# A change to a kernel

A Trainium2 kernel in raw Bass. Each change is traced through the code before it is run; then its result is given, and at the end why.

## The inputs

From the reference program:

~~~python
kernel_name = 'mk_gnn_preln_d2_gnn_r8_703ef8'
~~~

The reference program's inputs, by name, type and shape:

~~~text
x: float32 [6250, 256]
src: int32 [106250]
dst: int32 [106250]
edge_weight: float32 [106250]
L0_gnn_ln6_g: float32 [256]
L0_gnn_ln6_b: float32 [256]
L0_gnn_W6: float32 [256, 256]
L0_gnn_b6: float32 [256]
L0_gnn_ln7_g: float32 [256]
L0_gnn_ln7_b: float32 [256]
L0_gnn_W7: float32 [256, 256]
L0_gnn_b7: float32 [256]
L0_gnn_Wp: float32 [256, 256]
L0_gnn_bp: float32 [256]
L1_gnn_gat_W: float32 [256, 256]
L1_gnn_att_src: float32 [4, 64]
L1_gnn_att_dst: float32 [4, 64]
L1_gnn_gat_bias: float32 [256]
L1_gnn_prelu1_a: float32 [256]
L1_gnn_Wq: float32 [256, 256]
L1_gnn_bq: float32 [256]
L1_gnn_Wk: float32 [256, 256]
L1_gnn_bk: float32 [256]
L1_gnn_Wv: float32 [256, 256]
L1_gnn_bv: float32 [256]
L1_gnn_Wskip: float32 [256, 256]
L1_gnn_bskip: float32 [256]
L1_gnn_prelu2_a: float32 [256]
~~~

## The kernel

This version passes the check below. Parts that the changes do not touch are left out, as marked.

~~~python
from contextlib import ExitStack
import concourse.bass as bass
# ... lines 3 to 8 stand in the diff
N = 6250
E = 106250
D = 256
H = 4
HC = D // H
U = 8
GE = U * P
NG = -(-E // GE)
NC = NG * U
NT = -(-N // P)
# ... lines 19 to 21 left out
RW = D + 1
AGW = 264
UW = 16
GW = UW * P
# ... lines 26 to 36 stand in the diff
class Shared:
    pass
class Tally:
    def __init__(self, eng, sem):
        self.eng, self.sem, self.base, self.k = eng, sem, 0, 0
    def at(self, base):
        self.base, self.k = base, 0
    def chain(self, ins):
        self.k += 1
        ins.then_inc(self.sem, 1)
# ... lines 47 to 52 left out
def semaphores(nc, c, tag):
# ... lines 54 to 57 left out
    def sem(name):
        sems.append(nc.alloc_semaphore(tag + name))
        return sems[-1]
    c.callback(release)
    return sem
def hold(m, eng):
    eng.sem_inc(m.held[str(eng.engine)], 1)
# ... lines 65 to 71 left out
def prepare(nc, m, a):
    TB = 4
    NTB = NGW // TB
    A = 8
    B = P // A
    LB = 7
    NLB = NT // LB
    HG = NGW // 2
    assert NTB * TB == NGW and NLB * LB == NT and HG * 2 == NGW
    with ExitStack() as c:
        sb = lambda n, s, d=F32: c.enter_context(nc.sbuf_tensor("in_" + n, s, d))
        sem = semaphores(nc, c, "in_")
        pt = c.enter_context(nc.psum_tensor("in_ps", [P, 4, 512], F32))
        psW = c.enter_context(nc.psum_tensor("in_psW", [TB * A, 2, 512], F32))
        psX, psD = (c.enter_context(nc.psum_tensor("in_" + n, [P, 512], F32)) for n in ("psX", "psD"))
        dstR, loF, hiF = sb("dstR", [P, NC], I32), sb("loF", [P, NC]), sb("hiF", [P, NC])
# ... lines 88 to 92 left out
        st = sb("st", [P, LB, 6])
        degT, posT, disT = (sb(n, [NT, P]) for n in ("degT", "posT", "disT"))
# ... lines 95 to 100 stand in the diff
        mks = sb("mks", [NGW, 3, P + 1])
        d0w, spw, rew = (sb(n, [1, NGW + 1], I32) for n in ("d0w", "spw", "rew"))
        d0wf, rewf = sb("d0wf", [1, NGW + 1]), sb("rewf", [1, NGW + 1])
        inw, exw, zero = (sb(n, [1, NGW]) for n in ("inw", "exw", "zero"))
# ... lines 105 to 109 left out
        s_x = [sem(f"x{j}") for j in range(NLB)]
        s_h0 = [sem(f"h0{j}") for j in range(NLB)]
# ... lines 112 to 121 stand in the diff
        WLOADS = ((m.w6, "W6T"), (m.w7, "W7T"), (m.wp, "WpT"), (gw, "gat_W"), (gwT, "gat_WT"), (att, "att"),
                  (wqT, "WqT"), (wkb, "WkTb"), (m.wv, "Wv"), (m.wsk, "Wskip"))
# ... lines 124 to 126 left out
        def _(pool):
            y = Tally(pool, s_hd)
# ... lines 129 to 134 stand in the diff
                                    base=0, pattern=[[-1, P]], channel_multiplier=1)
            nc.gpsimd.memset(m.eps[:], LN_EPS)
            nc.gpsimd.memset(zrow[:], 0.0).then_inc(s_set, 1)
            nc.gpsimd.memset(acc[:], 0.0).then_inc(s_set, 1)
            pool.wait_ge(s_acc, 1)
            hold(m, pool)
            for k in range(2):
                pool.wait_ge(s_half[k], 16)
                for g in range(k * HG, k * HG + HG):
                    d0, = load_wide(nc, m, pool, g, ("d0",))
                    to = acc[0:1, bass.ds(d0, P)]
                    y.chain(nc.gpsimd.tensor_tensor(to, to, part[0:1, (g % HG) * P:(g % HG) * P + P], ALU.add))
        @block.sync
        def _(sp):
# ... lines 149 to 151 left out
            sp.dma_start(m.wF[:, 0:NC], a["w_cols"]).then_inc(s_ld, 16)
            sp.dma_start(nxtI[:], a["next_cols"]).then_inc(s_ew, 16)
            sp.dma_start(endI[:], a["ends"].rearrange("k g p -> g k p")).then_inc(s_ew, 16)
            for k, n in enumerate(m.ROWS):
                sp.dma_start(m.rows[:, k, :], a[n].partition_broadcast(P)).then_inc(s_w, 16)
            sp.dma_start(m.srcI[:], a["src_cols"]).then_inc(s_w, 16)
            for t_, n in WLOADS:
# ... lines 159 to 166 stand in the diff
                    sp.dma_start(m.wsum.rearrange("(t g a b) -> g a t b", g=TB, a=A, b=B)[gi],
                                 sums[gi * A:gi * A + A, :, gi, :]).then_inc(s_wst, 16)
            sp.wait_ge(s_wst, 16 * TB)
            sp.dma_start(part[:], m.wsum[0:HG * P].rearrange("(a n) -> a n", a=1)).then_inc(s_half[0], 16)
            sp.wait_ge(s_set, 2)
            for t_, n in ((m.t3, AGW), (m.xa, D), (m.t2, D), (m.x1, RW), (m.t4, RW), (m.qk, RW)):
                sp.dma_start(t_[NP - P:NW, :].rearrange("(k p) n -> p k n", p=P), zrow[:, :, 0:n]).then_inc(s_st, 16)
            for t_, n in ((m.t1, D), (m.h0, RW)):
                sp.dma_start(t_[NP:NW, :], zrow[:, 0, 0:n]).then_inc(s_st, 16)
            sp.wait_ge(s_hd, HG)
            sp.dma_start(part[:], m.wsum[HG * P:NGW * P].rearrange("(a n) -> a n", a=1)).then_inc(s_half[1], 16)
            sp.wait_ge(s_hd, NGW)
# ... lines 179 to 184 stand in the diff
                else:
                    sp.wait_ge(s_scd, j - (j + 1) // 2 + 1)
# ... lines 187 to 193 stand in the diff
            dve.wait_ge(s_ld, 16 * 3)
            y.chain(nc.vector.memset(d0w[0:1, 0:1], 0))
            y.chain(nc.vector.memset(d0w[0:1, NGW:NGW + 1], N - 1))
            nc.vector.tensor_copy(d0wf[:], d0w[:]).then_inc(s_d0, 1)
            nc.vector.memset(m.relW[:, NC:NC + UW], -1.0)
            nc.vector.memset(m.wF[:, NC:NC + UW], 0.0)
            y.chain(nc.vector.tensor_copy(loF[:], dstR[:]))
            dve.wait_ge(s_rel, 1)
            grp = lambda t_: t_.rearrange("p (g u) -> p g u", u=UW)
# ... lines 203 to 251 left out
            with dve.If(total > 0):
                with dve.Fori(0, NGW) as g:
                    d0, nwin, xb = load_wide(nc, m, dve, g, ("d0", "nwin", "xb"))
                    hold(m, dve)
                    with dve.If(nwin > 1):
                        with dve.Fori(1, nwin) as i:
# ... lines 258 to 268 left out
                            to = acc[0:1, bass.ds(window_start(nc, d0, i), P)]
# ... lines 270 to 360 left out
        def _(pe):
            pe.wait_ge(s_set, 1)
            pe.wait_ge(s_d0, 1)
            nc.tensor.matmul(pt[:, 3, 0:NGW], m.ones[0:1, :], d0wf[0:1, 0:NGW], start=True, stop=True).then_inc(s_rel, 1)
            for t in range(NTB):
                pe.wait_ge(s_lo, t + 1)
                pe.wait_ge(s_hi, t + 1)
                to = psW[:, t // 8, t % 8 * TB * B:(t % 8 + 1) * TB * B]
                for u in range(UW):
                    last = nc.tensor.matmul(to, hi[:, t % 2, u].rearrange("p g a -> p (g a)"),
                                            lo[:, t % 2, u].rearrange("p g b -> p (g b)"), start=(u == 0), stop=(u == UW - 1))
# ... lines 372 to 377 stand in the diff
            hold(m, pe)
            with pe.If(total > 0):
                with pe.Fori(0, NGW) as g:
                    nwin, xb = load_wide(nc, m, pe, g, ("nwin", "xb"))
                    hold(m, pe)
                    with pe.If(nwin > 1):
                        with pe.Fori(1, nwin) as i:
# ... lines 385 to 410 left out
        def _(act):
# ... lines 412 to 417 left out
            def normalise(j, part_, kind, s_nm, s_nrm):
                act.wait_ge(s_nm, j + 1)
                for i in range(LB):
                    to = h[:, j * LB + i, :]
                    last = nc.scalar.activation(to, to, kind, scale=r[:, part_, i:i + 1], bias=nm[:, part_, i:i + 1])
# ... lines 423 to 426 left out
            def first_half(j):
# ... lines 428 to 433 stand in the diff
            deviation(1, 0, s_var1, s_sd1)
            for j in range(NLB):
                if j + 1 < NLB:
                    first_half(j + 1)
                deviation(j, 1, s_var2, s_sd2)
                if j + 2 < NLB:
# ... lines 440 to 453 left out
def gcn_layer(nc, m, tag, layer):
# ... lines 455 to 460 left out
    with ExitStack() as c:
        sb = lambda n, s, d=F32: c.enter_context(nc.sbuf_tensor(tag + n, s, d))
        sem = semaphores(nc, c, tag)
        psb = lambda n: c.enter_context(nc.psum_tensor(tag + n, [P, 512], F32))
        G = sb("G", [P, NBW, UW, D])
        oh, scol = sb("oh", [P, UW, P]), sb("scol", [P, 1])
        relx, stage = sb("relx", [P, UW]), sb("stage", [P, D])
        wx = sb("wx", [P, UW])
        own, rec, xin = sb("own", [P, D]), sb("rec", [P, RW]), sb("xin", [P, D])
        res, dis = rec[:, 0:D], rec[:, D:RW]
        a, o1r, o2, nb, xb = sb("a", [P, D]), sb("o1", [P, RW]), sb("o2", [P, D]), sb("nb", [P, D]), sb("xb", [P, D])
        o1 = o1r[:, 0:D]
        lt, t3 = sb("lt", [P, 3, D]), sb("t3", [P, AGW])
        st, mv, sd, rd = sb("st", [P, 6]), sb("mv", [P, 2]), sb("sd", [P, 1]), sb("rd", [P, 1])
        ps, psT, psO, psP, psG = (psb(n) for n in ("ps", "psT", "psO", "psP", "psG"))
# ... lines 476 to 530 left out
        def _(dve):
# ... lines 532 to 538 left out
            def node(n, between):
# ... lines 540 to 550 left out
                if layer == 1:
                    y.chain(nc.vector.scalar_tensor_tensor(o1, o1, 0.0, res, ALU.max, ALU.add))
                    nc.vector.tensor_copy(o1r[:, D:RW], dis)
                    src = o1
                else:
# ... lines 556 to 559 left out
                    src = o2[:]
# ... lines 561 to 655 left out
        def _(act):
            def evict(n, r, ready, done):
                act.wait_ge(ready, n + 1)
                hold(m, act)
                nc.scalar.activation(lt[:, r, :], psT[:, 0:D], ACT.Copy).then_inc(done, 1)
# ... lines 661 to 693 left out
def gat_layer(nc, m):
    tag = "g3_"
    LD, ST, NQ = 16, 32, UW // QW
    GL = UW * 16
    SW = HC + 1
    with ExitStack() as c:
        sb = lambda n, s, d=F32: c.enter_context(nc.sbuf_tensor(tag + n, s, d))
        sem = semaphores(nc, c, tag)
        psb = lambda n, s: c.enter_context(nc.psum_tensor(tag + n, s, F32))
        G, Gp = sb("G", [P, NBW, UW, AGW]), sb("Gp", [P, 2, UW, AGW])
        oh, ohT, ohx = sb("oh", [P, 2, UW, P]), sb("ohT", [P, UW, P]), sb("ohx", [P, UW, P])
        relx, relz, scol, stage = sb("relx", [P, UW]), sb("relz", [P, UW]), sb("scol", [P, H]), sb("stage", [P, AGW])
        win, winx, mkr = sb("win", [P, 2, H]), sb("winx", [P, H]), sb("mkr", [H, 2, 3 * (P + 1)])
        L, F, W, M, W2 = (sb(n, [P, H, UW]) for n in ("L", "F", "W", "M", "W2"))
        T, z, mkx = sb("T", [P, 2, H, UW]), sb("z", [P, H, UW + 1]), sb("mkx", [P, 2, H, UW])
        run, In, Lb, Out = sb("run", [H, P + 1]), sb("In", [H, P]), sb("Lb", [H, P + 1]), sb("Out", [H, P])
        pf, rec, e = sb("pf", [1, H]), sb("rec", [P, AGW]), sb("e", [P, 2, H])
        v, v2, t4, lt, q_ = sb("v", [P, D]), sb("v2", [P, D]), sb("t4r", [P, RW]), sb("lt", [P, 2, P]), sb("q", [P, RW])
        mx, ls, m2, ab, sm, rs = (sb(n, [P, H]) for n in ("mx", "ls", "m2", "ab", "sm", "rs"))
        psA, psP, psT, ps, psN, psO, psR = (psb("psA", [P, 512]), psb("psP", [P, 512]), psb("psT", [P, 2, 512]), psb("ps", [P, 512]),
                                            psb("psN", [P, 512]), psb("psO", [P, 512]), psb("psR", [P, 512]))
# ... lines 715 to 809 left out
        def _(dve):
# ... lines 811 to 818 left out
            def extra_hot(k, i, fill):
                nc.vector.tensor_scalar(relz[:], cols(m.relW, k), m.steps[:, bass.ds(i, 1)], None, ALU.subtract).then_inc(s_xch, 1)
                dve.wait_ge(s_xch, fill + 1)
                for u in range(UW):
                    last = nc.vector.tensor_scalar(ohx[:, u, :], m.iota[:], relz[:, u:u + 1], None, ALU.is_equal)
                last.then_inc(s_xoh, 1)
                dve.wait_ge(s_xoh, fill + 1)
                hold(m, dve)
# ... lines 827 to 903 left out
            def body(k, kq, kh, b):
# ... lines 905 to 964 left out
                if logits:
                    dve.wait_ge(s_bt, k + 1)
                    hold(m, dve)
                    edge = m.mkFL[:, bass.ds(k, 1)].rearrange("p a j u -> p (a j) u")
# ... lines 969 to 1009 left out
        def _(pe):
            def turn_quad(src, q, s_to):
                for u in range(q * QW, q * QW + QW):
                    last = nc.tensor.transpose(psT[:, q % 2, (u % QW) * P:(u % QW) * P + P], src[:, u, :], m.ident[:])
                last.then_inc(s_to, 1)
            def turn_hot(k, b, q):
                pe.wait_ge(s_oh, k * NQ + q + 1)
                if q >= 2 or not (isinstance(k, int) and k == 0):
                    pe.wait_ge(s_oT, k * NQ + q - 1)
                hold(m, pe)
                turn_quad(oh[:, b % 2], q, s_T)
# ... lines 1021 to 1041 left out
            def body(k, kq, kh, b):
                logits, agg, lead = parts(k)
# ... lines 1044 to 1067 left out
                if logits:
                    with pe.If(nwin > 1):
                        with pe.Fori(1, nwin) as i:
                            e0 = xb + i - 1
# ... lines 1072 to 1131 left out
        def _(act):
            def evict(to, q, count, s_from, s_to):
                act.wait_ge(s_from, count + q + 1)
                hold(m, act)
                nc.scalar.activation(to[:, q * QW:q * QW + QW, :].rearrange("p u n -> p (u n)"), psT[:, q % 2, :],
                                     ACT.Copy).then_inc(s_to, 1)
# ... lines 1138 to 1156 left out
            def finish(n):
                act.wait_ge(s_red, n + 1)
                hold(m, act)
                nc.scalar.activation(stage[:], ps[:, 0:AGW], ACT.Copy).then_inc(s_ev, 1)
# ... lines 1161 to 1163 left out
            def body(k, kq, kh, b):
                logits, agg, lead = parts(k)
# ... lines 1166 to 1225 left out
def transformer_layer(nc, m):
    tag = "g4_"
    LD, ST, NQ = 32, 16, UW // QW
    GL = QW * 16
    with ExitStack() as c:
        sb = lambda n, s, d=F32: c.enter_context(nc.sbuf_tensor(tag + n, s, d))
        sem = semaphores(nc, c, tag)
        psb = lambda n, s: c.enter_context(nc.psum_tensor(tag + n, s, F32))
        G = sb("G", [P, NBW, UW, RW])
        oh, ohT, ohx = sb("oh", [P, 4, UW, P]), sb("ohT", [P, UW, P]), sb("ohx", [P, UW, P])
# ... lines 1236 to 1258 stand in the diff
        def passes(eng, body):
            for k in range(3):
                body(k, k // NBW, k // 2, k % NBW)
            with eng.Fori(0, (NGW - 4) // NLOOP) as t:
# ... lines 1263 to 1266 left out
        def parts(k):
            if not isinstance(k, int):
                return True, True, True, True
            return k < NGW, 1 <= k <= NGW, k >= 2, k + 1 < NGW
        group = lambda k: min(k, NGW) if isinstance(k, int) else k
        @block.gpsimd
# ... lines 1273 to 1278 stand in the diff
                if g >= NBW:
                    pool.wait_ge(s_ok, g - NBW + 1)
                for u in range(UW):
                    if g >= NBW and u % QW == 0:
                        pool.wait_ge(s_aq, (g - NBW) * NQ + u // QW + 1)
                    pool.indirect_dma_start(G[:, b, u, :], None, m.t4, IOA(ap=m.srcI[:, g * UW + u:g * UW + u + 1],
                                                                           axis=0)).then_inc(s_g[b][u // QW], 16)
        @block.sync
        def _(sp):
# ... lines 1288 to 1290 left out
            def store(n, start):
                sp.wait_ge(s_res, n + 1)
                sp.wait_ge(s_st, n * ST + ST)
                hold(m, sp)
                sp.dma_start(m.out[bass.ds(start, P), :], o[:]).then_inc(s_st, 16)
# ... lines 1296 to 1299 left out
                store(n, before)
# ... lines 1301 to 1306 stand in the diff
                    if agg or chain:
# ... lines 1308 to 1313 stand in the diff
                        hold(m, sp)
                    sp.dma_start(mkr[:, b % 2, :], m.rmask[bass.ds(k * (3 * (P + 1)), 3 * (P + 1))]
# ... lines 1316 to 1318 left out
                    with sp.If(nwin > 1):
                        with sp.Fori(1, nwin) as i:
                            sp.wait_ge(s_xpa, (xb + i - 1) * UW + 1)
                            hold(m, sp)
                            sp.dma_start(winx[:], m.qk[bass.ds(window_start(nc, d0, i), P), :]).then_inc(s_xwin, 16)
                if agg:
# ... lines 1325 to 1328 left out
                    with sp.If(nwin > 1):
                        with sp.Fori(1, nwin) as i:
# ... lines 1331 to 1337 stand in the diff
            store(base, last)
            sp.wait_ge(s_st, (base + 2) * ST)
            hold(m, sp)
        @block.vector
# ... lines 1342 to 1350 stand in the diff
                dve.wait_ge(s_xoh, fill + 1)
                hold(m, dve)
            def dot(b, u, into, counter):
                nc.vector.tensor_tensor_reduce(out=junk[:, u % 2, :], in0=G[:, b, u, :], in1=psA[:, u % 2, 0:RW], scale=1.0, scalar=0.0,
                                               op0=ALU.mult, op1=ALU.add, accum_out=into[:, u:u + 1]).then_inc(counter, 1)
            def node_sum(n):
                dve.wait_ge(s_ev, n + 1)
                hold(m, dve)
                nc.vector.tensor_scalar(rs[:], stage[:, D:RW], 1e-16, None, ALU.add).then_inc(s_sum, 1)
# ... lines 1360 to 1384 left out
            def logits_more(k, b, nwin, xb, xb2):
                hold(m, dve)
                with dve.If(nwin > 1):
# ... lines 1388 to 1394 stand in the diff
                            if u >= 2:
                                dve.wait_ge(s_xpu, e0 * (UW + 1) + u - 1)
                            dot(b, u, Lp, s_xpu)
                        dve.wait_ge(s_xpu, e0 * (UW + 1) + UW)
                        hold(m, dve)
                        nc.vector.tensor_tensor(L[:, b % 2], L[:, b % 2], Lp[:], ALU.add).then_inc(s_xpu, 1)
                        dve.wait_ge(s_xpu, e0 * (UW + 1) + UW + 1)
                        hold(m, dve)
            def aggregate_more(k, nwin, xb, filled):
                hold(m, dve)
                with dve.If(nwin > 1):
# ... lines 1406 to 1412 stand in the diff
                dve.wait_ge(s_mk[r], kh * 16 + 16)
                dve.wait_ge(s_rt, k + 1)
                if not (isinstance(k, int) and k == 0):
                    dve.wait_ge(s_cpy, k)
                hold(m, dve)
                nc.vector.tensor_tensor_scan(run[:, 1:P + 1], mkr[:, r, 0:128], psR[0:1, P:2 * P], run[:, 0:1],
                                             ALU.add, ALU.max).then_inc(s_run, 1)
            def row_backward(r):
                nc.vector.tensor_tensor_scan(Lb[:, 0:P][:, ::-1], mkr[:, r, 129:257][:, ::-1], psR[0:1, 0:P][:, ::-1], -BIG,
                                             ALU.add, ALU.max).then_inc(s_Lb, 1)
# ... lines 1423 to 1455 left out
            def body(k, kq, kh, b):
                logits, chain, agg, lead = parts(k)
# ... lines 1458 to 1461 left out
                nwin2, xb2, n2 = 1, 0, 0
                if agg:
                    nwin2, xb2 = load_pack(nc, m, dve, k - 2)
                    n2 = xb2 + (k - 2)
# ... lines 1466 to 1471 left out
                for u in range(UW):
# ... lines 1473 to 1499 left out
                    if lead and u == 7:
                        dve.wait_ge(s_oh, (k + 1) * NQ)
                        hold(m, dve)
                        nc.vector.tensor_copy(relx[:, r], cols(m.relW, k + 2)).then_inc(s_relx, 1)
# ... lines 1504 to 1508 left out
                    if agg and u == 11:
                        node_halves(n2)
                    if agg and u == 12:
# ... lines 1512 to 1517 stand in the diff
                    logits_more(k, b, nwin, xb, xb2)
                    nc.vector.tensor_tensor_scan(F[:], m.mk01[:, bass.ds(k, 1), 0].rearrange("p a u -> p (a u)"), L[:, r], -BIG,
                                                 ALU.add, ALU.max).then_inc(s_F, 1)
                    dve.wait_ge(s_F, k + 1)
                    hold(m, dve)
                    nc.vector.tensor_tensor_scan(W[:, ::-1], m.mk01[:, bass.ds(k, 1), 1].rearrange("p a u -> p (a u)"), F[:, ::-1], -BIG,
# ... lines 1524 to 1534 stand in the diff
                    last.then_inc(s_oh, 1)
            passes(dve, body)
            base, = load_wide(nc, m, dve, NGW, ("base",))
# ... lines 1538 to 1553 stand in the diff
                hold(m, pe)
                for j, src in enumerate((an, an, own, own)):
                    nc.tensor.transpose(psN[:, j * P:j * P + P], src[:, (j % 2) * P:(j % 2) * P + P], m.ident[:])
                nc.tensor.transpose(psO[0:1, 256:256 + P], an[:, D:RW], m.ident[:]).then_inc(s_turn, 1)
            def node_multiply(n):
                pe.wait_ge(s_lt, n + 1)
# ... lines 1560 to 1567 stand in the diff
                nwin2, xb2, n2 = 1, 0, 0
                if agg:
                    nwin2, xb2 = load_pack(nc, m, pe, k - 2)
                    n2 = xb2 + (k - 2)
# ... lines 1572 to 1591 stand in the diff
                    pe.wait_ge(s_s1, k)
                    hold(m, pe)
                    nc.tensor.transpose(psR[0:1, 0:P], W[:, 0:1], m.ident[:])
                    nc.tensor.transpose(psR[0:1, P:2 * P], W[:, UW - 1:UW], m.ident[:]).then_inc(s_rt, 1)
                def row_back():
                    pe.wait_ge(s_s2, k)
                    hold(m, pe)
                    nc.tensor.transpose(psB[:, 0:1], In[:], m.ident[0:1, 0:1])
                    nc.tensor.transpose(psB[:, 1:2], Out[:], m.ident[0:1, 0:1]).then_inc(s_bt, 1)
                def carry_factor():
                    pe.wait_ge(s_exp, k)
                    hold(m, pe)
                    nc.tensor.matmul(psF, m.ones[0:1, :], p[0:1, r1, UW:UW + 1], start=True, stop=True).then_inc(s_pf, 1)
                if agg:
                    with pe.If(nwin2 < 2):
                        pe.sem_inc(s_ok, 1)
                if logits:
                    pe.wait_ge(s_win[r], kh * 16 + 16)
                    hold(m, pe)
                for s in range(UW):
                    if logits:
# ... lines 1613 to 1626 stand in the diff
                        node_multiply(n2)
                    if chain and s == 12:
                        carry_factor()
                if logits:
# ... lines 1631 to 1645 stand in the diff
                                if u >= 2:
                                    pe.wait_ge(s_xpu, e0 * (UW + 1) + u - 1)
                                    hold(m, pe)
                                nc.tensor.matmul(psA[:, u % 2, 0:RW], ohx[:, u, :], winx[:], start=True, stop=True).then_inc(s_xpa, 1)
                            pe.wait_ge(s_xpu, e0 * (UW + 1) + UW)
                            hold(m, pe)
                if agg:
                    with pe.If(nwin2 > 1):
                        with pe.Fori(1, nwin2) as i:
                            node_turn(n2 + i)
                            node_multiply(n2 + i)
                            pe.wait_ge(s_ev, n2 + i + 1)
# ... lines 1658 to 1690 stand in the diff
                last.then_inc(s_to, 1)
            def weigh_quad(q, b, r):
                weigh(range(q * QW, q * QW + QW), oh[:, b], r, s_gp)
            def body(k, kq, kh, b):
                logits, chain, agg, lead = parts(k)
                b1, r1, r = (b - 1) % 4, (b - 1) % 2, b % 2
                xb2 = 0
                if agg:
# ... lines 1699 to 1711 stand in the diff
                        act.wait_ge(s_pf, k - 2)
                    hold(m, act)
                    nc.scalar.activation(p[:, r1], z[:], ACT.Exp).then_inc(s_exp, 1)
                    act.wait_ge(s_exp, k)
# ... lines 1716 to 1734 stand in the diff
                            act.wait_ge(s_xoh, xb + nwin - 1 + xb2 + i)
                            hold(m, act)
                            weigh(range(UW), ohx, r, s_xop)
# ... lines 1738 to 1748 stand in the diff
def build(nc, a, out):
    with ExitStack() as c:
        sb = lambda n, s, d=F32: c.enter_context(nc.sbuf_tensor(n, s, d))
        m = Shared()
        m.ROWS = ("g6", "c6", "b6", "g7", "c7", "b7", "bp", "gat_bias", "prelu1", "prelu2")
        m.ident, m.ones, m.iota = sb("ident", [P, P]), sb("ones", [P, P]), sb("iota", [P, P])
        m.iotap, m.eps = sb("iotap", [P, 1]), sb("eps", [P, 1])
        m.srcI, m.relW = sb("srcI", [P, NC], I32), sb("relW", [P, NC + UW])
        m.mk01, m.mkFL = sb("mk01", [P, NGW, 2, UW]), sb("mkFL", [P, NGW, 2, UW])
# ... lines 1758 to 1764 stand in the diff
        m.x, m.out = a["x"], out
        m.xa, m.t1, m.t2 = (dram(n, (NW, D)) for n in ("xa", "t1", "t2"))
        m.h0, m.x1 = dram("h0", (NW, RW)), dram("x1", (NW, RW))
# ... lines 1768 to 1773 stand in the diff
            sb = lambda n, s, d=F32: first.enter_context(nc.sbuf_tensor(n, s, d))
            m.lastE, m.wF, m.first = sb("lastE", [P, NC]), sb("wF", [P, NC + UW]), sb("first", [P, NT])
# ... lines 1776 to 1782 left out
def kernel(**inputs):
# ... lines 1784 to 1791 left out
    src = np.concatenate([i["src"], np.zeros(pad, np.int32)])
# ... lines 1793 to 1795 left out
    after = per(dst[2:], UW - 1).copy()
# ... lines 1797 to 1817 left out
    return run(nc, [ins], core_ids=[0]).results[0]["out"][:N]
~~~

## The check

Each version is built for the chip and then run in the instruction-level simulator with its race detector on. The run must end, and the outputs must be finite and agree with the reference within bounds. A version can fail by a data race, a semaphore race, a deadlock, NaN or inf, wrong values, a read of memory that it has not written, or a refusal by the build. The simulator fills memory that was never written with NaN and refuses most reads of bytes that still belong to an earlier tile.

## Change 1, to the kernel above

~~~diff
--- before.py
+++ after.py
@@ -3,6 +3,7 @@
 from concourse import mybir
 F32 = mybir.dt.float32
 I32 = mybir.dt.int32
+I16 = mybir.dt.int16
 ALU = mybir.AluOpType
 ACT = mybir.ActivationFunctionType
 P = 128
@@ -26,11 +27,13 @@
 NGW = NC // UW
 NBW = 4
 QW = 4
+RB = 32
 NLOOP = 8
 LN_EPS = 1e-5
 BIG = 1.0e30
 IOA = bass.IndirectOffsetOnAxis
 TW = 6
+NCH = -(-NC // P)
 TABLE_BITS = (1 << 14) - 1
 TABLE_FITS = "the table is worked out from the group's own destinations"
 WINDOW_FITS = "a group's windows end less than P nodes after the next group's first node"
@@ -95,6 +98,7 @@
         dis = sb("dis", [P, NT])
         relz, wx = sb("relz", [P, UW]), sb("wx", [P, UW])
         ohx = lo[:].rearrange("p r u g b -> p (r u g b)")
+        rr = sb("rr", [P, NCH, P], I16)
         nxtI, nxtF = sb("nxtI", [P, NGW], I32), sb("nxtF", [P, NGW])
         endI, endF = sb("endI", [NGW, 4, P], I32), sb("endF", [NGW, 4, P])
         con, sgl, nex = sb("con", [NGW, P]), sb("sgl", [NGW, P]), sb("nex", [NGW, P])
@@ -112,10 +116,10 @@
         s_half = [sem(f"half{k}") for k in range(2)]
         (s_set, s_ld, s_ew, s_seg, s_w, s_v, s_d0, s_rel, s_rel2, s_lo, s_hi, s_mm, s_sums, s_wst, s_tab, s_xo, s_xm, s_acc,
          s_xq, s_hd, s_ast, s_dg, s_var1, s_sd1, s_nm1, s_nrm1, s_var2, s_sd2, s_nm2, s_nrm2, s_gc, s_sq, s_dis, s_dT, s_dd, s_sca,
-         s_scd, s_st, s_pw, s_col) = (sem(n) for n in (
+         s_scd, s_st, s_pw, s_col, s_ct, s_rr) = (sem(n) for n in (
              "set", "ld", "ew", "seg", "w", "v", "d0", "rel", "rel2", "lo", "hi", "mm", "sums", "wst", "tab", "xo", "xm", "acc",
              "xq", "hd", "ast", "dg", "var1", "sd1", "nm1", "nrm1", "var2", "sd2", "nm2", "nrm2", "gc", "sq", "dis", "dT", "dd", "sca",
-             "scd", "st", "pw", "col"))
+             "scd", "st", "pw", "col", "ct", "rr"))
         block = c.enter_context(nc.Block())
         rows = lambda t_: t_[0:NP, :].rearrange("(t p) n -> p t n", p=P)
         batch = lambda j: slice(j * LB, j * LB + LB)
@@ -129,6 +133,7 @@
             nc.gpsimd.iota(m.iota[:], [[1, P]], base=0, channel_multiplier=0, allow_small_or_imprecise_dtypes=True)
             nc.gpsimd.iota(m.iotap[:], [[1, 1]], base=0, channel_multiplier=1, allow_small_or_imprecise_dtypes=True)
             nc.gpsimd.memset(m.ones[:], 1.0)
+            nc.gpsimd.memset(m.bvs[:], 0.0)
             nc.gpsimd.memset(m.ident[:], 0.0).then_inc(s_set, 1)
             pool.wait_ge(s_set, 1)
             nc.gpsimd.affine_select(out=m.ident[:], in_=m.ident[:], compare_op=ALU.not_equal, fill=1.0,
@@ -159,8 +164,9 @@
                 sp.dma_start(t_[:], a[n].rearrange("(k p) n -> p k n", p=P)).then_inc(s_w, 16)
             with nc.allow_non_contiguous_dma(reason="a column of biases"):
                 sp.dma_start(bqc[:], a["bq"].rearrange("(k p) -> p k", p=P)).then_inc(s_w, 16)
-            for t_, n in ((m.bv, "bv"), (m.bsk, "bskip")):
-                sp.dma_start(t_[:], a[n].rearrange("(a n) -> a n", a=1)).then_inc(s_w, 16)
+            sp.wait_ge(s_set, 1)
+            for r, n in ((0, "bv"), (RB, "bskip")):
+                sp.dma_start(m.bvs[r:r + 1, :], a[n].rearrange("(a n) -> a n", a=1)).then_inc(s_w, 16)
             sp.wait_ge(s_sums, 2)
             with nc.allow_non_contiguous_dma(reason="the blocks of a group's own rows and columns"):
                 for gi in range(TB):
@@ -179,6 +185,10 @@
             sp.dma_start(m.degd.rearrange("(a n) -> a n", a=1), acc[0:1, 0:NP]).then_inc(s_ast, 16)
             sp.wait_ge(s_ast, 16)
             sp.dma_start(degT[:], m.degd.rearrange("(t n) -> t n", n=P)).then_inc(s_dg, 16)
+            sp.wait_ge(s_rr, 1)
+            places = m.relrow.rearrange("(c w e) -> w c e", w=P, e=P)
+            sp.dma_start(places[:, 0:NC // P, :], rr[:, 0:NC // P, :]).then_inc(s_st, 16)
+            sp.dma_start(places[0:NC % P, NC // P, :], rr[0:NC % P, NC // P, :]).then_inc(s_st, 16)
             for j in range(NLB):
                 if j in ON_ACT:
                     sp.wait_ge(s_sca, ON_ACT.index(j) + 1)
@@ -187,7 +197,7 @@
                 sp.dma_start(rows(m.t1)[:, batch(j), :], h[:, batch(j), :]).then_inc(s_st, 16)
             sp.wait_ge(s_seg, 1)
             sp.dma_start(m.rmask.rearrange("(g e) -> g e", e=3 * (P + 1)), mks[:].rearrange("g k e -> g (k e)")).then_inc(s_st, 16)
-            sp.wait_ge(s_st, 16 * (8 + NLB + 1))
+            sp.wait_ge(s_st, 16 * (8 + 2 + NLB + 1))
         @block.vector
         def _(dve):
             y = Tally(dve, s_v)
@@ -372,6 +382,13 @@
                 last.then_inc(s_mm, 1)
             pe.wait_ge(s_d0, 2)
             nc.tensor.matmul(pt[:, 2, 0:NGW], m.ones[0:1, :], rewf[0:1, 0:NGW], start=True, stop=True).then_inc(s_rel2, 1)
+            pe.wait_ge(s_set, 2)
+            for c_ in range(NCH):
+                n_ = min(P, NC - c_ * P)
+                to = psX[0:n_, c_ * P:c_ * P + P] if c_ < 4 else psD[0:n_, (c_ - 3) * P:(c_ - 2) * P]
+                last = nc.tensor.transpose(to, m.relW[:, c_ * P:c_ * P + n_], m.ident[:])
+            last.then_inc(s_ct, 1)
+            pe.wait_ge(s_rr, 1)
             pe.wait_ge(s_tab, 1)
             hold(m, pe)
             total, = load_wide(nc, m, pe, NGW, ("xb",))
@@ -428,6 +445,11 @@
                 normalise(j, 0, ACT.Relu, s_nm1, s_nrm1)
                 act.wait_ge(s_nrm1, j + 1)
                 act.dma_start(rows(m.h0)[:, batch(j), 0:D], h[:, batch(j), :]).then_inc(s_h0[j], 16)
+            act.wait_ge(s_ct, 1)
+            whole, over = NC // P, NC % P
+            nc.scalar.activation(rr[:, 0:4, :].rearrange("p c e -> p (c e)"), psX[:], ACT.Copy)
+            nc.scalar.activation(rr[:, 4:whole, :].rearrange("p c e -> p (c e)"), psD[:, P:(whole - 3) * P], ACT.Copy)
+            nc.scalar.activation(rr[0:over, whole, :], psD[0:over, (whole - 3) * P:(whole - 2) * P], ACT.Copy).then_inc(s_rr, 1)
             act.wait_ge(s_set, 2)
             deviation(0, 0, s_var1, s_sd1)
             first_half(0)
@@ -1236,23 +1258,25 @@
         relx, relz, scol, stage = sb("relx", [P, 2, UW]), sb("relz", [P, UW]), sb("scol", [P, 2]), sb("stage", [P, RW])
         win, winx, junk = sb("win", [P, 2, RW]), sb("winx", [P, RW]), sb("junk", [P, 2, RW])
         mkr = sb("mkr", [1, 2, 3 * (P + 1)])
+        relb = sb("relb", [P, 4, UW * P], I16)
         L, p = sb("L", [P, 2, UW]), sb("p", [P, 2, UW + 1])
         F, W, W2, M, Lp = (sb(n, [P, UW]) for n in ("F", "W", "W2", "M", "Lp"))
         T, z = sb("T", [P, 2, UW]), sb("z", [P, UW + 1])
         run, In, Lb, Out = sb("run", [1, P + 1]), sb("In", [1, P]), sb("Lb", [1, P + 1]), sb("Out", [1, P])
-        own, xa, an, lt, sa = sb("own", [P, D]), sb("xa", [P, D]), sb("an", [P, RW]), sb("lt", [P, 4, P]), sb("sa", [1, P])
+        own, xa, an, lt, sa = sb("own", [P, D]), sb("xa", [P, D]), sb("an", [P, RW]), sb("lt", [P, 4, P]), sb("sa", [RB + 1, P])
         v, o, rs = sb("v", [P, D]), sb("o", [P, D]), sb("rs", [P, 1])
-        psA, psT, ps, psN, psO, psR = (psb("psA", [P, 2, 512]), psb("psT", [P, 2, 512]), psb("ps", [P, 512]),
-                                       psb("psN", [P, 512]), psb("psO", [P, 512]), psb("psR", [P, 512]))
+        psA, ps, psN, psO, psR = (psb("psA", [P, 2, 512]), psb("ps", [P, 2, 512]), psb("psN", [P, 512]),
+                                   psb("psO", [P, 512]), psb("psR", [P, 512]))
         psB, psF = psR[:, 256:258], psR[:, 272:273]
         s_g = [[sem(f"gath{b}{q}") for q in range(NQ)] for b in range(NBW)]
         s_mk = [sem(f"mk{b}") for b in range(2)]
         s_win = [sem(f"win{b}") for b in range(2)]
-        (s_zero, s_relx, s_oh, s_T, s_oT, s_pa, s_pu, s_aq, s_ok, s_agx, s_ev, s_scol, s_pf, s_F, s_s1, s_rt, s_run, s_Lb, s_In,
-         s_s2, s_cpy, s_bt, s_edge, s_W2, s_M, s_z, s_exp, s_gp, s_xch, s_xoh, s_xop, s_xT, s_xoT, s_xpa, s_xpu, s_xwin, s_own,
+        s_rb = [sem(f"rb{b}") for b in range(4)]
+        (s_zero, s_relx, s_oh, s_hT, s_pa, s_pu, s_aq, s_ok, s_agx, s_ev, s_scol, s_pf, s_F, s_s1, s_rt, s_run, s_Lb, s_In,
+         s_s2, s_cpy, s_bt, s_edge, s_W2, s_M, s_z, s_exp, s_gp, s_xch, s_xoh, s_xop, s_xpa, s_xpu, s_xwin, s_own,
          s_sum, s_x1, s_turn, s_lt, s_prod, s_out, s_res, s_st) = (sem(n) for n in (
-             "zero", "relx", "oh", "T", "oT", "pa", "pu", "aq", "ok", "agx", "ev", "scol", "pf", "F", "s1", "rt", "run", "Lb", "In",
-             "s2", "cpy", "bt", "edge", "W2", "M", "z", "exp", "gp", "xch", "xoh", "xop", "xT", "xoT", "xpa", "xpu", "xwin", "own",
+             "zero", "relx", "oh", "hT", "pa", "pu", "aq", "ok", "agx", "ev", "scol", "pf", "F", "s1", "rt", "run", "Lb", "In",
+             "s2", "cpy", "bt", "edge", "W2", "M", "z", "exp", "gp", "xch", "xoh", "xop", "xpa", "xpu", "xwin", "own",
              "sum", "x1", "turn", "lt", "prod", "out", "res", "st"))
         block = c.enter_context(nc.Block())
         cols = lambda t_, k: t_[:, bass.ds(k * UW, UW)]
@@ -1273,6 +1297,10 @@
         def _(pool):
             nc.gpsimd.memset(run[:], -BIG)
             nc.gpsimd.memset(Lb[:], -BIG)
+            nc.gpsimd.memset(sa[:], 0.0).then_inc(s_zero, 1)
+            pool.wait_ge(s_zero, 1)
+            nc.gpsimd.memset(sa[RB:RB + 1, :], 1.0).then_inc(s_zero, 1)
+            pool.wait_ge(s_zero, 2)
             nc.gpsimd.memset(stage[:], 0.0).then_inc(s_zero, 1)
             for g in range(NGW):
                 b = g % NBW
@@ -1301,6 +1329,8 @@
             def window(k, r):
                 d0, = load_wide(nc, m, sp, k, ("d0",))
                 sp.dma_start(win[:, r, :], m.qk[bass.ds(d0, P), :]).then_inc(s_win[r], 16)
+            def places(k, b):
+                sp.dma_start(relb[:, b % 4, :], m.relrow[bass.ds(k * (UW * P), UW * P)].partition_broadcast(P)).then_inc(s_rb[b % 4], 16)
             def body(k, kq, kh, b):
                 logits, chain, agg, lead = parts(k)
                 if lead:
@@ -1308,6 +1338,11 @@
                         sp.wait_ge(s_pa, k * UW)
                         hold(m, sp)
                     window(k + 1, (b + 1) % 2)
+                if lead and not (isinstance(k, int) and k + 2 >= NGW):
+                    if agg:
+                        sp.wait_ge(s_s1, k - 1)
+                        hold(m, sp)
+                    places(k + 2, b + 2)
                 if logits:
                     if agg:
                         sp.wait_ge(s_s2, k - 1)
@@ -1331,7 +1366,9 @@
                             turn(base + i, window_start(nc, d0, i), window_start(nc, d0, i - 1))
             sp.sem_inc(s_xpa, 1)
             sp.sem_inc(s_st, ST)
+            places(0, 0)
             window(0, 0)
+            places(1, 1)
             load(0, 0)
             passes(sp, body)
             base, last = load_wide(nc, m, sp, NGW, ("base", "last"))
@@ -1342,9 +1379,20 @@
         def _(dve):
             def hot(b, u):
                 return nc.vector.tensor_scalar(oh[:, b % 4, u, :], m.iota[:], relx[:, b % 2, u:u + 1], None, ALU.is_equal)
-            def extra_hot(k, i, fill):
+            def turned_hot(b, value, q):
+                dve.wait_ge(s_rb[b % 4], value)
+                hold(m, dve)
+                nc.vector.tensor_scalar(ohT[:, q * QW:q * QW + QW, :].rearrange("p u e -> p (u e)"),
+                                        relb[:, b % 4, q * QW * P:(q + 1) * QW * P], m.iotap[:, 0:1], None,
+                                        ALU.is_equal).then_inc(s_hT, 1)
+            def extra_turned(b, i, fill):
+                nc.vector.tensor_scalar(ohx[:].rearrange("p u e -> p (u e)"), relb[:, b % 4, :], m.steps[:, bass.ds(i, 1)],
+                                        m.iotap[:, 0:1], ALU.subtract, ALU.is_equal).then_inc(s_xoh, 1)
+                dve.wait_ge(s_xoh, fill + 1)
+                hold(m, dve)
+            def extra_hot(k, i, fill, ch):
                 nc.vector.tensor_scalar(relz[:], cols(m.relW, k), m.steps[:, bass.ds(i, 1)], None, ALU.subtract).then_inc(s_xch, 1)
-                dve.wait_ge(s_xch, fill + 1)
+                dve.wait_ge(s_xch, ch + 1)
                 for u in range(UW):
                     last = nc.vector.tensor_scalar(ohx[:, u, :], m.iota[:], relz[:, u:u + 1], None, ALU.is_equal)
                 last.then_inc(s_xoh, 1)
@@ -1388,7 +1436,7 @@
                     with dve.Fori(1, nwin) as i:
                         dve.wait_ge(s_agx, xb2 + 1)
                         hold(m, dve)
-                        extra_hot(k, i, xb + xb2 + i - 1)
+                        extra_turned(b, i, xb + xb2 + i - 1)
                         e0 = xb + i - 1
                         for u in range(UW):
                             dve.wait_ge(s_xpa, e0 * UW + u + 2)
@@ -1406,7 +1454,7 @@
                     with dve.Fori(1, nwin) as i:
                         dve.wait_ge(s_agx, xb + i)
                         hold(m, dve)
-                        extra_hot(k, i, filled + i - 1)
+                        extra_hot(k, i, filled + i - 1, xb + i - 1)
                         node_all(xb + k + i)
                         hold(m, dve)
             def row_forward(k, r, kh):
@@ -1512,6 +1560,8 @@
                         node_join(n2)
                     if chain and u == 13:
                         carry_column(k - 1, r1)
+                    if lead and u in (7, 10, 13, 15):
+                        turned_hot(b + 1, (kq + (b + 1) // 4) * 16 + 16, (7, 10, 13, 15).index(u))
                 if logits:
                     dve.wait_ge(s_pu, k * UW + UW)
                     hold(m, dve)
@@ -1524,11 +1574,13 @@
                                                  ALU.add, ALU.max).then_inc(s_s1, 1)
                 if agg:
                     aggregate_more(k - 2, nwin2, xb2, xb + nwin - 1 + xb2)
-            dve.wait_ge(s_zero, 1)
+            dve.wait_ge(s_zero, 3)
             dve.sem_inc(s_agx, 1)
             nc.vector.tensor_copy(relx[:, 0], m.relW[:, 0:UW]).then_inc(s_relx, 1)
             nc.vector.tensor_copy(relx[:, 1], m.relW[:, UW:2 * UW]).then_inc(s_relx, 1)
             dve.wait_ge(s_relx, 2)
+            for q in range(NQ):
+                turned_hot(0, 16, q)
             for u in range(UW):
                 last = hot(0, u)
                 if u % QW == QW - 1:
@@ -1538,16 +1590,6 @@
             node_all(base)
         @block.tensor
         def _(pe):
-            def turn_quad(src, q, s_to):
-                for u in range(q * QW, q * QW + QW):
-                    last = nc.tensor.transpose(psT[:, q % 2, (u % QW) * P:(u % QW) * P + P], src[:, u, :], m.ident[:])
-                last.then_inc(s_to, 1)
-            def turn_hot(k, b, q):
-                pe.wait_ge(s_oh, k * NQ + q + 1)
-                if q >= 2 or not (isinstance(k, int) and k == 0):
-                    pe.wait_ge(s_oT, k * NQ + q - 1)
-                hold(m, pe)
-                turn_quad(oh[:, b % 4], q, s_T)
             def node_turn(n):
                 pe.wait_ge(s_x1, n + 1)
                 pe.wait_ge(s_own, n * LD + LD)
@@ -1560,8 +1602,7 @@
                 hold(m, pe)
                 for j in range(4):
                     nc.tensor.matmul(psO[:, 0:D], lt[:, j, :], (m.wv, m.wsk)[j // 2][:, j % 2, :], start=(j == 0), stop=False)
-                nc.tensor.matmul(psO[:, 0:D], sa[:], m.bv[:], start=False, stop=False)
-                nc.tensor.matmul(psO[:, 0:D], m.ones[0:1, :], m.bsk[:], start=False, stop=True).then_inc(s_prod, 1)
+                nc.tensor.matmul(psO[:, 0:D], sa[:], m.bvs[:], start=False, stop=True).then_inc(s_prod, 1)
             def body(k, kq, kh, b):
                 logits, chain, agg, lead = parts(k)
                 b2, r, r1 = (b - 2) % NBW, b % 2, (b - 1) % 2
@@ -1572,20 +1613,19 @@
                 nwin, xb = load_pack(nc, m, pe, group(k))
                 def score(u):
                     if u % QW == 0:
-                        pe.wait_ge(s_oT, k * NQ + u // QW + 1)
+                        pe.wait_ge(s_hT, k * NQ + u // QW + 1)
                     if u >= 2 or not (isinstance(k, int) and k == 0):
                         pe.wait_ge(s_pu, k * UW + u - 1)
                     nc.tensor.matmul(psA[:, u % 2, 0:RW], ohT[:, u, :], win[:, r, :], start=True, stop=True).then_inc(s_pa, 1)
                 def add(u):
-                    if u == 0:
-                        pe.wait_ge(s_ev, n2 + 1)
-                        hold(m, pe)
                     if u % QW == 0:
                         pe.wait_ge(s_gp, (k - 2) * NQ + u // QW + 1)
                     if u == UW - 1:
+                        pe.wait_ge(s_ev, n2 + 1)
+                        hold(m, pe)
                         pe.wait_ge(s_scol, k - 1)
-                        nc.tensor.matmul(ps[0:1, 0:RW], scol[:, b % 2:b % 2 + 1], stage[:], start=False, stop=False)
-                    last = nc.tensor.matmul(ps[:, 0:RW], oh[:, b2, u, :], G[:, b2, u, :], start=(u == 0), stop=(u == UW - 1))
+                        nc.tensor.matmul(ps[0:1, r, 0:RW], scol[:, b % 2:b % 2 + 1], stage[:], start=False, stop=False)
+                    last = nc.tensor.matmul(ps[:, r, 0:RW], oh[:, b2, u, :], G[:, b2, u, :], start=(u == 0), stop=(u == UW - 1))
                     if u % QW == QW - 1:
                         last.then_inc(s_aq, 1)
                 def row_turn():
@@ -1613,14 +1653,10 @@
                         score(s)
                     if agg:
                         add(s)
-                    if logits and s == 2:
-                        turn_hot(k, b, NQ - 1)
                     if chain and s == 3:
                         row_turn()
                     if agg and s == 4:
                         node_turn(n2)
-                    if lead and s in (6, 10, 14):
-                        turn_hot(k + 1, b + 1, (s - 6) // QW)
                     if chain and s == 7:
                         row_back()
                     if agg and s == 8:
@@ -1631,15 +1667,7 @@
                     with pe.If(nwin > 1):
                         with pe.Fori(1, nwin) as i:
                             e0 = xb + i - 1
-                            pe.wait_ge(s_oT, (k + 2) * NQ - 1 if lead else (k + 1) * NQ)
                             pe.wait_ge(s_xoh, xb + xb2 + i)
-                            hold(m, pe)
-                            for q in range(NQ):
-                                if q >= 2:
-                                    pe.wait_ge(s_xoT, e0 * NQ + q - 1)
-                                    hold(m, pe)
-                                turn_quad(ohx, q, s_xT)
-                            pe.wait_ge(s_xoT, e0 * NQ + NQ)
                             pe.wait_ge(s_xwin, e0 * 16 + 16)
                             hold(m, pe)
                             for u in range(UW):
@@ -1658,33 +1686,26 @@
                             pe.wait_ge(s_xop, xb2 + i)
                             hold(m, pe)
                             for u in range(UW):
-                                last = nc.tensor.matmul(ps[:, 0:RW], ohx[:, u, :], G[:, b2, u, :], start=(u == 0), stop=(u == UW - 1))
+                                last = nc.tensor.matmul(ps[:, r, 0:RW], ohx[:, u, :], G[:, b2, u, :], start=(u == 0), stop=(u == UW - 1))
                             last.then_inc(s_agx, 1)
                         pe.wait_ge(s_agx, xb2 + nwin2)
                         hold(m, pe)
                         pe.sem_inc(s_ok, 1)
-            for q in range(NQ - 1):
-                turn_hot(0, 0, q)
             passes(pe, body)
             base, = load_wide(nc, m, pe, NGW, ("base",))
             node_turn(base)
             node_multiply(base)
         @block.scalar
         def _(act):
-            def evict(to, q, count, s_from, s_to):
-                act.wait_ge(s_from, count + q + 1)
-                hold(m, act)
-                nc.scalar.activation(to[:, q * QW:q * QW + QW, :].rearrange("p u n -> p (u n)"), psT[:, q % 2, :],
-                                     ACT.Copy).then_inc(s_to, 1)
             def node(n):
                 act.wait_ge(s_turn, n + 1)
                 hold(m, act)
                 nc.scalar.activation(lt[:].rearrange("p j e -> p (j e)"), psN[:], ACT.Copy)
-                nc.scalar.activation(sa[:], psO[0:1, 256:256 + P], ACT.Copy).then_inc(s_lt, 1)
-            def finish(n):
+                nc.scalar.activation(sa[0:1, :], psO[0:1, 256:256 + P], ACT.Copy).then_inc(s_lt, 1)
+            def finish(n, r):
                 act.wait_ge(s_x1, n + 1)
                 hold(m, act)
-                nc.scalar.activation(stage[:], ps[:, 0:RW], ACT.Copy).then_inc(s_ev, 1)
+                nc.scalar.activation(stage[:], ps[:, r, 0:RW], ACT.Copy).then_inc(s_ev, 1)
             def weigh(us, src, r, s_to):
                 for u in us:
                     last = nc.scalar.activation(src[:, u, :], src[:, u, :], ACT.Copy, scale=p[:, r, u:u + 1])
@@ -1699,13 +1720,8 @@
                     nwin2, xb2 = load_pack(nc, m, act, k - 2)
                     n2 = xb2 + (k - 2)
                 nwin, xb = load_pack(nc, m, act, group(k))
-                if logits:
-                    evict(ohT, NQ - 1, k * NQ, s_T, s_oT)
                 if agg:
                     node(n2)
-                if lead:
-                    evict(ohT, 0, (k + 1) * NQ, s_T, s_oT)
-                    evict(ohT, 1, (k + 1) * NQ, s_T, s_oT)
                 if chain:
                     act.wait_ge(s_z, k)
                     if not (isinstance(k, int) and k < 3):
@@ -1716,19 +1732,12 @@
                     hold(m, act)
                     weigh_quad(0, b1, r1)
                     weigh_quad(1, b1, r1)
-                if lead:
-                    evict(ohT, 2, (k + 1) * NQ, s_T, s_oT)
                 if chain:
                     weigh_quad(2, b1, r1)
                     weigh_quad(3, b1, r1)
                 if agg:
                     act.wait_ge(s_aq, (k - 1) * NQ)
-                    finish(n2)
-                if logits:
-                    with act.If(nwin > 1):
-                        with act.Fori(1, nwin) as i:
-                            for q in range(NQ):
-                                evict(ohx, q, (xb + i - 1) * NQ, s_xT, s_xoT)
+                    finish(n2, r)
                 if agg:
                     with act.If(nwin2 > 1):
                         with act.Fori(1, nwin2) as i:
@@ -1738,11 +1747,9 @@
                             node(n2 + i)
                             act.wait_ge(s_agx, xb2 + i + 1)
                             hold(m, act)
-                            finish(n2 + i)
-            act.wait_ge(s_zero, 1)
+                            finish(n2 + i, r)
+            act.wait_ge(s_zero, 3)
             act.sem_inc(s_ev, 1)
-            for q in range(NQ - 1):
-                evict(ohT, q, 0, s_T, s_oT)
             passes(act, body)
             base, = load_wide(nc, m, act, NGW, ("base",))
             node(base)
@@ -1758,7 +1765,7 @@
         m.steps, m.rcolW = sb("steps", [P, NT]), sb("rcolW", [P, NGW + 1])
         m.ctw = sb("ctw", [1, NGW * TW + TW], I32)
         m.wv, m.wsk = (sb(n, [P, 2, D]) for n in ("wv", "wsk"))
-        m.bv, m.bsk = sb("bvr", [1, D]), sb("bskr", [1, D])
+        m.bvs = sb("bvs", [RB + 1, D])
         m.rows = sb("rows", [P, len(m.ROWS), D])
         m.row = lambda n: m.rows[:, m.ROWS.index(n), :]
         dram = lambda n, s: nc.dram_tensor(n, s, F32, kind="Internal").ap()
@@ -1768,6 +1775,7 @@
         m.wsum, m.degd = dram("wsum", (NGW * P,)), dram("degd", (NP,))
         m.t3, m.t4, m.qk = dram("t3", (NW, AGW)), dram("t4", (NW, RW)), dram("qk", (NW, RW))
         m.rmask = dram("rmask", (NGW * 3 * (P + 1),))
+        m.relrow = nc.dram_tensor("relrow", (NCH * P * P,), I16, kind="Internal").ap()
         m.held = {str(e.engine): c.enter_context(nc.semaphore(f"held{k}"))
                   for k, e in enumerate((nc.sync, nc.scalar, nc.vector, nc.tensor, nc.gpsimd))}
         with ExitStack() as first:
~~~

### Trace

1. The diff, hunk by hunk.
 - Constants: I16, RB=32, NCH=ceil(832/128)=7. (GE=1024, NG=104, NC=832, NGW=52, NT=49.)
 - Prep: `rr` [P,7,128] I16; semaphores s_ct and s_rr; a pool memset of `m.bvs`; SP loads bvs rows 0 and 32; two DMAs fill `m.relrow`; the final s_st count gains 2; PE transposes relW into psX and psD; ACT copies them to rr.
 - Transformer memory: `relb` [P,4,2048] I16, `sa` with 33 partitions, psT dropped, `ps` two banks, s_rb and s_hT added, four transpose semaphores removed.
 - Pool: sa memsets, with s_zero reaching 3. SP: `places`. DVE: `turned_hot`, `extra_turned`, and a `ch` argument.
 - PE: transposes removed, biases merged, the s_ev wait moved, ps indexed by r. ACT: evictions removed, `finish(n, r)`.
 - Build: bvs and relrow.

2. Do the prep transposes land where ACT reads? c_=0..3 fill psX. c_=4 goes to psD 128:256, c_=5 to 256:384, and c_=6 to psD[0:64, 384:512]. With whole=6 and over=64, ACT reads psX[:], psD[:,128:384] and psD[0:64,384:512]. These match exactly. PE continues only after `pe.wait_ge(s_rr, 1)`, so its later use of those banks cannot meet ACT's reads. The lines writing relW[:, 0:NC] are left out; PE comes here after every s_lo and s_hi wait.

3. Is the identity ready? s_set reaches 2 at the zrow memset, issued after `affine_select` on the Pool queue. An SBUF read by another engine after that wait follows Pool's earlier work, as the engine's queue is strict FIFO. Closed. For bvs, its memset precedes the ident memset that raises s_set to 1, and SP waits for 1 before writing rows 0 and 32. Two s_w increments are replaced by two.

4. DRAM layout. `places` puts rr[w,c,e] at (c*128+w)*128+e, which is column*128+edge. The first DMA writes c=0..5; the second writes w=0..63 of c=6. Elements written are 0..106495, that is 832*128. relrow holds 7*16384=114688 elements, so 106496..114687 have no writer. The two added DMAs agree with `8 + 2 + NLB + 1`.

5. Space. Globals come to about 38616 bytes per partition. The transformer has G 65792, oh 32768, ohT and ohx 16384, relb 16384, and about 20000 for the rest, so near 151300. The total is about 189900, below 208 KiB. PSUM is psA 2 + ps 2 + psN, psO, psR = 7 banks.

6. Merged bias. sa is zero except row 0 (written by ACT) and row 32 (ones); bvs is zero except rows 0 and 32. The K=33 product is sa0*bv + bskip. The memset starting at partition 32 is quadrant aligned. `pool.wait_ge(s_zero, 1)` and then 2 order the memsets, and ACT and DVE both wait for 3. Closed.

7. Can DVE overwrite ohT while PE reads it? Quads 0..3 of k+1 are written after u=7, 10, 13 and 15. Dot u needs score u, and each quad's last score is 3, 7, 11 and 15. The wait on s_pa for main dots is left out, but a dot consumes that score's PSUM. PE waits `s_hT` for k*4+q+1; four startup increments serve group 0, then four per body. At k=0, q=0 the wait is 1; at k=51, q=3 it is 208=52*4. The counts agree.

8. Extra windows. `extra_turned` compares relb-steps with iotap, the transposed form of extra_hot. Its s_xoh fill is xb+xb2+i-1, and PE waits for xb+xb2+i. s_xch now counts aggregate extras only, and `ch = xb + i - 1` is that count. ohx reuse is held by `s_agx, xb2 + 1` and by the completed extra dots. Both pointer scalars are fp32, which the Trainium skill (VectorE page on scalar operands) requires to share a dtype. The int16 stream converts exactly.

9. Two ps banks. PE adds group k-2 into bank r without waiting for s_ev at u=0. That bank was last used in iteration k-2; iteration k-1's add(15) waited `s_ev, n2 + 1`, which covers its eviction. ACT evicts one bank while PE fills the other. stage is read at u=15 only after the moved wait. Extras still wait for s_ev n2+i+1 before reusing bank r. Closed.

10. relb slots. Iteration k loads group k+2 into slot (b+2)%4, whose last reader is group k-2. For k=2, slot 0 is reloaded after s_s1>=1, and that increment follows group 0's logits_more. DVE's value `(kq + (b + 1) // 4) * 16 + 16` is right: group 4 waits for 32 on s_rb[0]. No reuse race.

11. The last trips of `places`. Bodies 0,1,2 are static. Fori(0, 48//8=6) with eight bodies per trip covers k=3..50, and the tail is static. The tail lines are left out, but parts() makes a dynamic k always lead, which fits 50 as the last dynamic value. The guard is `if lead and not (isinstance(k, int) and k + 2 >= NGW)`. For a dynamic k the isinstance test is false, so the guard admits everything. At k=50 it runs places(52, ...), with offset 52*2048=106496 and length 2048. This is inside relrow's 114688 elements, so it is not out of bounds.

12. Who writes 106496..108543? By step 4, nobody: the transposes stop at `n_ = min(P, NC - c_ * P)` = 64 and the DMA stops at `0:NC % P`. relW's padding columns 832..847 never enter rr. So the broadcast DMA reads 2048 elements of unwritten DRAM. Could its values reach an output? Turned_hot for group 52 would need lead at k=51, and 52<52 is false, so slot 0's contents are never used. Wrong values are excluded; the read itself remains. Its dtype is int16, which has no NaN, so a detector keyed only on float NaN could miss it.

13. The same DMA increments s_rb[0] a fourteenth time. DVE waits on that semaphore for groups 0..48, at most 208, while this increment brings it to 224. Nothing printed waits for it before the `release` callback. The Trainium skill (DMA page) says only the full completion count proves the data landed. The body of release is left out, so this is a possible semaphore fault, and it comes later than the read.

14. Weighing. The new ohT path, the bank split and the counts hold. The fault found on every schedule is places(52) in the last dynamic body, reading relrow past its written 106496 elements. It is met before the transformer layer's semaphore release. Doubt remains because the bytes are int16 and unused. The forecast is a refused read of memory never written, with a silent pass as the main alternative.

Verdict before the run: it reads memory that it has not written, or goes out of bounds (chance of passing: 42 in 100).

### Result

The version read memory that it had not written, or went out of bounds.

~~~text
RuntimeError: Attempt to read data for DRAM tensor relrow accessed memory that's uninitialized
~~~

## Trying a fix

Steps 11 and 12 found it: the uninitialized part of DRAM tensor relrow that places(52) reads at dynamic k=50 is 106496..108543. The transposes and DMAs stop at column NC; relW's UW padding columns, memset to -1.0, fill exactly that range. Step 13's unwaited increment gets a wait too.

~~~diff
--- before.py
+++ after.py
@@ -34,5 +34,5 @@
 IOA = bass.IndirectOffsetOnAxis
 TW = 6
-NCH = -(-NC // P)
+NCH = -(-(NC + UW) // P)
 TABLE_BITS = (1 << 14) - 1
 TABLE_FITS = "the table is worked out from the group's own destinations"
@@ -188,6 +188,7 @@
             sp.wait_ge(s_rr, 1)
             places = m.relrow.rearrange("(c w e) -> w c e", w=P, e=P)
-            sp.dma_start(places[:, 0:NC // P, :], rr[:, 0:NC // P, :]).then_inc(s_st, 16)
-            sp.dma_start(places[0:NC % P, NC // P, :], rr[0:NC % P, NC // P, :]).then_inc(s_st, 16)
+            whole, over = (NC + UW) // P, (NC + UW) % P
+            sp.dma_start(places[:, 0:whole, :], rr[:, 0:whole, :]).then_inc(s_st, 16)
+            sp.dma_start(places[0:over, whole, :], rr[0:over, whole, :]).then_inc(s_st, 16)
             for j in range(NLB):
                 if j in ON_ACT:
@@ -385,5 +386,5 @@
             pe.wait_ge(s_set, 2)
             for c_ in range(NCH):
-                n_ = min(P, NC - c_ * P)
+                n_ = min(P, NC + UW - c_ * P)
                 to = psX[0:n_, c_ * P:c_ * P + P] if c_ < 4 else psD[0:n_, (c_ - 3) * P:(c_ - 2) * P]
                 last = nc.tensor.transpose(to, m.relW[:, c_ * P:c_ * P + n_], m.ident[:])
@@ -447,5 +448,5 @@
                 act.dma_start(rows(m.h0)[:, batch(j), 0:D], h[:, batch(j), :]).then_inc(s_h0[j], 16)
             act.wait_ge(s_ct, 1)
-            whole, over = NC // P, NC % P
+            whole, over = (NC + UW) // P, (NC + UW) % P
             nc.scalar.activation(rr[:, 0:4, :].rearrange("p c e -> p (c e)"), psX[:], ACT.Copy)
             nc.scalar.activation(rr[:, 4:whole, :].rearrange("p c e -> p (c e)"), psD[:, P:(whole - 3) * P], ACT.Copy)
@@ -1372,4 +1373,6 @@
             load(0, 0)
             passes(sp, body)
+            sp.wait_ge(s_rb[NGW % 4], (NGW // 4 + 1) * 16)
+            hold(m, sp)
             base, last = load_wide(nc, m, sp, NGW, ("base", "last"))
             store(base, last)
~~~

The last transpose, copy and DMA now carry 80 columns, so relrow is written through 108543, where places(52) ends. No tile grows and the DMA count stays. The added wait expects 14 increments on s_rb[0], 224, and all 14 are issued. The padding memset precedes later DVE work that PE likely waits for through s_lo and s_hi. The main risk is a second fault that the first one hid. Chance of passing: 80 in 100.

The patched version passed the check.

The run confirms that the unwritten read is gone and that nothing behind it fails the check; the patched version was not run on a chip. The patch cures the fault: every element that `places(52, ...)` reads now has a writer. It gives up nothing of the change and keeps one load that no group uses. The added wait on `s_rb[0]` was not tested alone, so its need is not proven. The lines that raise `s_lo` and `s_hi` are left out, so the order of the padding memset before the widened transpose rests on them and on the clean run of the race detector.

## Why change 1 failed

The rule is that a DMA may not read unwritten bytes of an Internal DRAM tensor, whether or not their values are used; it comes from the stated check and the message. Before the change there was no `relrow`. The window prefetch under `lead` reached only k + 1, which is group 51 in the last dynamic body. The copy `cols(m.relW, k + 2)` already reached group 52 there, but `relW` has `UW` padding columns that the kernel fills with -1.0; `relrow` got no such filled padding.

By the code, the stray values harm no result on a chip: group 52 has no `turned_hot` and no logits, and the range is allocated. In the failing version that DMA's completion has no printed wait, and its effect on a chip was not run.

The trace in hindsight. The forecast was right. Step 11 decided it, with the written extent from step 4 and the missing writer in step 12. The result settles the doubt in steps 12 and 14 whether an int16 read with unused values would be noticed: it is refused. The mapping of the loop to k = 3..50 rested on left-out lines of `passes`; the message fits it without naming k. The possible second fault of step 13, a fourteenth increment of slot 0's semaphore (224 against a highest wait of 208), remains as an increment in the patched version, but SP now waits for 224 after its passes. Whether it would have failed by itself was not run.

To carry over. When a change adds a prefetch or makes one reach further ahead, check that the end guard also acts on dynamic loop values, since a test behind `isinstance(k, int)` does not, or that the extra range it reads has been written. Compare the last dynamic trip's range with what was written, not with the padded allocation.
